# A change to a kernel

A Trainium2 kernel in raw Bass. Each change is traced through the code before it is run; then its result is given, and at the end why.

## The inputs

The reference program's inputs, by name, type and shape:

~~~text
x: float32 [6250, 512]
src: int32 [106250]
dst: int32 [106250]
L0_gnn_Wq: float32 [512, 512]
L0_gnn_bq: float32 [512]
L0_gnn_Wv: float32 [512, 512]
L0_gnn_bv: float32 [512]
L0_gnn_Wg: float32 [512, 512]
L0_gnn_bg: float32 [512]
L0_gnn_gamma: float32 [512]
L0_gnn_beta: float32 [512]
~~~

## The kernel

This version passes the check below. Parts that the changes do not touch are left out, as marked.

~~~python
from contextlib import ExitStack
import numpy as np
import concourse.bass as bass
from concourse import mybir
F32 = mybir.dt.float32
F32R = mybir.dt.float32r
F16 = mybir.dt.float16
BF16 = mybir.dt.bfloat16
I32 = mybir.dt.int32
U32 = mybir.dt.uint32
U16 = mybir.dt.uint16
ALU = mybir.AluOpType
ACT = mybir.ActivationFunctionType
AX = mybir.AxisListType
P = 128
# ... lines 16 to 18 left out
PAIR = 520
# ... lines 20 to 25 left out
def done(n):
    return n + (1 + LEAD)
def freed(n, depth):
    return n + (1 + LEAD - depth)
def build_layer(nc, x, x_turned, src_by_chunk, dst_by_chunk, dst_flat, edges, Wq, bq, Wv, bv, Wg, bg, gamma, beta, out):
    N, D = x.shape
    E = edges
    B = D // P
    TILES = -(-N // P)
# ... lines 35 to 44 left out
    RING = 13
# ... lines 46 to 51 left out
    XT_RING = 4
# ... lines 53 to 72 left out
    assert B == 4 and TAIL and FULL == 48 and out_at(FULL) + 7 < STEPS and qv_at(0) >= -HEAD
    assert 3 * GROUP * HIST_TILES <= COLS and CHUNKS + PER_TILE <= COLS
    assert RING == 9 + PAIRS and RING <= LEAD and PER_TILE % HOT == 0
    table = nc.dram_tensor("scaled_g", [TILES * P, PAIR], F32).ap()
    values = nc.dram_tensor("values", [TILES * P, D], F32).ap()
    combined = nc.dram_tensor("gcn_plus_values", [TILES * P, D], F32).ap()
    own_values = nc.dram_tensor("own_rows_plus_values", [TILES * P, D], F32).ap()
    ctx = ExitStack()
    with ctx:
        def sb(name, shape, dt):
            return ctx.enter_context(nc.sbuf_tensor(name, shape, dt))
        def sem(name):
            return ctx.enter_context(nc.semaphore(name))
        def bank(name):
            return ctx.enter_context(nc.psum_tensor(name, [P, D], F32))
# ... lines 88 to 94 stand in the diff
            pass
        with nc.sbuf_tensor("operands_raw", [P, 8, D], F32) as operands_raw:
            pass
        operands = sb("operands", [P, 8, D], F32R)
        stage = sb("stage", [P, 6, D], F32)
        combine = sb("combine", [P, D], F32)
        bias = sb("bias", [P, 2, D], F32)
        extra_row = sb("extra_row", [P, PAIR], F32)
        extra_hot = sb("extra_hot", [P, P], BF16)
        extra_index = sb("extra_index", [P, 1], U32)
# ... lines 105 to 111 left out
        squares_out = sb("squares_out", [P, D], BF16)[:, :]
# ... lines 113 to 127 left out
        sums = sb("sums", [P, B, 4], F16)
        cs = sb("cs", [P, TILES, 6], F16)
        low_sums = sb("low_sums", [P, 2 * B], F32)
# ... lines 131 to 134 left out
        banks = [bank(f"bank{n}") for n in range(8)]
# ... lines 136 to 147 left out
        bias_raw = nodes[:, 12 * D:13 * D]
        neg = nodes[:, 40 * D:40 * D + COLS]
        degrees = nodes[:, 42 * D:42 * D + P]
        late = 44 * D
# ... lines 152 to 161 left out
        twice_room = pairs[:, :, :].rearrange("p a d -> p (a d)")
        dst_mod2, dst_div2 = (twice_room[:, n * COLS:(n + 1) * COLS].bitcast(BF16).rearrange("p (c two) -> p c two", two=2)
                              for n in range(2))
        hot_room = stage[:, 2:6, :].rearrange("p a d -> p (a d)")
        mod_hot = [hot_room[:, h * GROUP * 64:(h + 1) * GROUP * 64].bitcast(BF16).rearrange("p (c j) -> p c j", j=P)
                   for h in range(2)]
        DIVW = TILES + 1
        div_base = 2 * GROUP * 64
        div_hot = [hot_room[:, div_base + h * GROUP * DIVW // 2:div_base + (h + 1) * GROUP * DIVW // 2]
                   .bitcast(BF16).rearrange("p (c j) -> p c j", j=DIVW) for h in range(2)]
        iota_bf = sb("iota_bf", [P, P], BF16)
# ... lines 173 to 185 stand in the diff
            return max(0, pairs_until(t) - 1) if t < TILES else TILES
        FACTOR_GROUPS = [(0, HIST_TILES, SCALED - 1), (HIST_TILES, 40, SCALED + 7), (40, 45, SCALED + 11), (45, TILES, TILES)]
        def factors_for(n):
            return 1 + sum(n >= b for a, b, t in FACTOR_GROUPS)
        def plain(ap):
            return ap.bitcast(F32)
        def tile_of(ap, t, w=D):
            return ap[:, t * w:(t + 1) * w] if isinstance(t, int) else ap[:, bass.ds(t * w, w)]
        def dram_rows(ap, t, r):
            return ap[t * P:t * P + r, :] if isinstance(t, int) else ap[bass.ds(t * P, r), :]
        def rows_of(t):
            return TAIL if t == FULL else P
        def qv_slot(t):
            return (TILES + t) % XT_RING
        def column(ap, c):
            return ap[:, c:c + 1] if isinstance(c, int) else ap[:, bass.ds(c, 1)]
        s = {}
        for name in (
            "setup_done", "dst_loaded", "src_loaded", "nat_loaded", "bias_loaded", "src_kept",
            "pair_hi", "pair_split", "pair_scaled", "factors_ready", "own_scaled", "squared", "dst_placed", "own_summed", "x_hi", "x_split", "combined_stored",
# ... lines 206 to 212 stand in the diff
            "o_final", "o_scaled2", "dve_chain", "edges_f", "ident_ready", "raw_split",
            "limits_ready", "limits_turned", "ranges_ready",
            "ranges_turned", "schedule_ready", "dst_staged", "bins_used", "bins_ready", "g_x_split",
            "degrees_summed", "dinv_ready", "chunk_hot",
            "extra_ready", "gcn_summed", "v_summed", "spread_step", "extremes_turned",
            "factor_spread", "cs_split", "o_normed", "o_root1", "o_stats2",
            "o_root2", "variance_linked", "factors_linked", "norm_linked", "mix_linked",
            "affine_linked", "o_factors_linked", "g_raw_loaded", "q_raw_loaded", "v_raw_loaded",
        ):
# ... lines 222 to 224 left out
        x_loaded = [sem(f"x_loaded{n}") for n in range(XT_RING)]
# ... lines 226 to 258 left out
        def m_parts(g):
            return operands_f16[:, g % 4, 0:D], operands_f16[:, g % 4, D:2 * D]
        def m_values(g):
            return plain(operands[:, 4 + g % 4, :])
        def turned_parts(slot):
            return turned_banks[slot][:, :].bitcast(F16)
# ... lines 265 to 277 left out
        def _(sp):
            def g_load(t):
                if t - XT_RING >= V_FIRST:
                    sp.wait_ge(s["v_summed"], done(v_nth(t - XT_RING)))
                else:
                    sp.wait_ge(s["g_summed"], freed(t, XT_RING))
                sp.dma_start(operands_raw[:, 4 + t % XT_RING, :], x_turned[t, :, :]).then_inc(g_x_loaded[t % XT_RING], 16)
            def raw_load(raw, weight, arrived):
                sp.dma_start(raw, weight.rearrange("(k p) n -> p k n", p=P)).then_inc(s[arrived], 16)
            sp.dma_start(dst_i, dst_by_chunk).then_inc(s["dst_loaded"], 16)
            for t in range(XT_RING):
                g_load(t)
            raw_load(raws[1], Wq, "q_raw_loaded")
            raw_load(raws[2], Wv, "v_raw_loaded")
# ... lines 292 to 294 left out
            row = lambda v: v.rearrange("(a n) -> a n", a=1).to_broadcast([P, D])
# ... lines 296 to 298 left out
            def table_store(t):
                sp.wait_ge(s["pair_scaled"], t + 1)
                sp.wait_ge(s["pair_split"], t + 1)
                sp.dma_start(dram_rows(table, t, P), pairs[:, t % PAIRS, :]).then_inc(pair_stored[t % PAIRS], 16)
            def x_load(t):
                if t < XT_RING:
                    sp.wait_ge(s["v_summed"], done(v_nth(TILES - XT_RING + t)))
                else:
                    sp.wait_ge(s["q_summed"], freed(t, XT_RING))
                sp.dma_start(operands_raw[:, 4 + qv_slot(t), :], x_turned[t, :, :]).then_inc(x_loaded[t % XT_RING], 16)
            for t in range(0, TILES):
                for n in range(split_until(t - 1), min(split_until(t), TILES)):
                    table_store(n)
                if t + XT_RING < TILES:
                    g_load(t + XT_RING)
                elif t + XT_RING - TILES < QV_RING:
                    x_load(t + XT_RING - TILES)
# ... lines 316 to 367 left out
        def _(pool):
# ... lines 369 to 385 left out
            def pair_scale(n):
                pool.wait_ge(s["factors_ready"], factors_for(n))
                pool.wait_ge(pair_stored[n % PAIRS], n // PAIRS * 16)
                pool.tensor_copy(scale_of(pairs[:, n % PAIRS, :]), column(row_scale, n)).then_inc(s["pair_scaled"], 1)
# ... lines 390 to 396 left out
            def gather_tile(seq):
                at = seq % LAID * PER_TILE
                pool.wait_ge(s["chunk_indexed"], done(seq))
# ... lines 400 to 407 left out
                with pool.If(surplus > 0):
                    first, end = surplus_range(pool, seq)
                    with pool.Fori(first + PER_TILE, end) as c:
# ... lines 411 to 414 left out
                        pool.tensor_scalar(extra_dst[:, :], extra_dst[:, :], float(seq * P), None, ALU.subtract)
                        pool.tensor_copy(extra_index[:, :], column(src_cols, c))\
                            .then_inc(s["extra_indexed"], 1)
                        wait_apart(pool, s["extra_indexed"], had + (1 + LEAD))
                        pool.indirect_dma_start(
                            out=extra_row[:, :], out_offset=None, in_=table,
                            in_offset=bass.IndirectOffsetOnAxis(ap=extra_index[:, :], axis=0)
                        ).then_inc(s["extra_landed"], 16)
                        pool.reg_add(extras_done, extras_done, 1)
            for seq in range(0, TILES):
# ... lines 425 to 444 stand in the diff
            def square(n):
                act.wait_ge(s["g_kept"], done(n))
                act.wait_ge(s["squared"], n)
                act.activation(squares_out, tile_of(nodes, n), ACT.Square, accum_out=column(row_square, n))\
                    .then_inc(s["squared"], 1)
            def pair_hi(n):
                act.wait_ge(s["factors_ready"], factors_for(n))
                act.wait_ge(pair_stored[n % PAIRS], n // PAIRS * 16)
                act.activation(halves(pairs[:, n % PAIRS, :])[0], tile_of(nodes, n), ACT.Copy,
# ... lines 454 to 460 left out
            def v_square(t):
                act.wait_ge(s["v_kept"], done(v_nth(t)))
                if v_nth(t) > 0:
                    act.wait_ge(s["v_squared"], done(v_nth(t) - 1))
# ... lines 465 to 467 left out
                act.activation(squares, v_room(t), ACT.Square, accum_out=column(row_v_square, t))\
                    .then_inc(s["v_squared"], 1)
            def q_rectify(t):
                q = q_tile(t)
                act.wait_ge(s["q_biased"], done(t))
                act.activation(q, q, ACT.Relu).then_inc(s["q_rect"], 1)
            def q_root(t):
                st = stats[:, t % 3, :]
                act.wait_ge(s["q_stats"], done(t))
                act.activation(st[:, 2:3], st[:, 1:2], ACT.Sqrt, bias=ln_eps).then_inc(s["q_root"], 1)
            def q_normalise(t):
                q, st = q_tile(t), stats[:, t % 3, :]
                act.wait_ge(s["q_scaled"], done(t))
                act.wait_ge(s["q_paired"], freed(t, 2))
                if t == 0:
                    for n in range(QV_RING):
                        act.wait_ge(own_stored[n], 16 * len(range(n, EARLY_V, QV_RING)))
                act.activation(q_room(t), q, ACT.Relu, scale=st[:, 3:4], bias=st[:, 4:5],
                               accum_out=column(row_sum, t)).then_inc(s["q_kept"], 1)
            def q_first_half(t):
                act.wait_ge(s["q_kept"], done(t))
# ... lines 489 to 494 stand in the diff
                    act.activation(dinv[:, :], dinv[:, :], ACT.Sqrt).then_inc(s["root_taken"], 1)
                if t + 2 < TILES:
                    g_round(t + 2)
                if t == FULL:
# ... lines 499 to 510 stand in the diff
                if t == 20:
                    act.wait_ge(s["src_kept"], 1)
                if t == 36:
                    act.wait_ge(s["raw_split"], 1 + 2 * B)
                if t == 40:
                    act.wait_ge(s["limits_ready"], 1)
                if t == 47:
                    act.wait_ge(s["ranges_turned"], 1)
                begun, until = pairs_until(t - 1), pairs_until(t)
                for n in range(begun, min(begun + 2, until)):
                    pair_hi(n)
                g_keep(t, t % 2)
                if t > 0:
                    square(t - 1)
                if t > V_FIRST:
                    v_store(t - 1)
                    own_store(t - 1)
# ... lines 528 to 533 stand in the diff
            v_store(FULL)
            own_store(FULL)
            v_square(FULL)
            def lay_out(seq):
                first = act.value_load(column(schedule, seq), min_val=0, max_val=CHUNKS - 1)
                at = seq % LAID * PER_TILE
                if seq >= LAID:
                    act.wait_ge(s["chunk_hot"], done(chunk_number(seq - LAID, PER_TILE - 1)))
                    act.wait_ge(s["dst_placed"], seq - LAID + 1)
                act.copy(dst_slots[:, at:at + PER_TILE], dst_cols[:, bass.ds(first, PER_TILE)])\
                    .then_inc(s["dst_staged"], 1)
                act.copy(index_slots[:, at:at + PER_TILE], src_cols[:, bass.ds(first, PER_TILE)])\
                    .then_inc(s["chunk_indexed"], 1)
# ... lines 547 to 550 left out
            def store_combined(seq):
                act.wait_ge(s["gcn_combined"], done(seq))
                act.dma_start(dram_rows(combined, seq, P), combine[:, 0:D]).then_inc(s["combined_stored"], 16)
# ... lines 554 to 559 left out
            def moments_hi(sweep):
                act.wait_ge(s["scales_set"], 1)
                for b in range(B):
# ... lines 563 to 565 left out
            def o_round(n, slot):
                act.wait_ge(s["o_turned"], done(n))
                act.wait_ge(s["o_products"], freed(n, 2))
                act.copy(operands_f16[:, slot, :], turned_parts(slot)).then_inc(s["o_hi"], 1)
            def o_root(n, j, which):
                st = stats[:, j, :]
                act.wait_ge(s[f"o_stats{which}"], done(n))
                act.activation(operands[:, 5 + n % 2, :], stage[:, 2 + j, :], ACT.Square, bias=st[:, 1:2],
                               accum_out=st[:, 2:3]).then_inc(s[f"o_squared{which}"], 1)
                act.wait_ge(s[f"o_squared{which}"], n + 1)
                act.activation(st[:, 2:3], st[:, 2:3], ACT.Sqrt, bias=ln_eps, scale=1.0 / D)\
                    .then_inc(s[f"o_root{which}"], 1)
            def o_last(n, j, r):
                z = stage[0:r, 2 + j, :]
                act.wait_ge(s["o_final"], done(n))
                act.activation(z, z, ACT.Identity, scale=stats[0:r, j, 3:4], bias=stats[0:r, j, 4:5])\
                    .then_inc(s["o_scaled2"], 1)
                act.wait_ge(s["o_scaled2"], done(n))
                act.dma_start(dram_rows(out, n, r), z).then_inc(o_stored[j], 16)
            for q in range(-HEAD, STEPS + DRAIN):
                seq, k = q // PER_TILE, q % PER_TILE
                if 0 < q < STEPS and seq > 0 and k == 6:
                    store_combined(seq - 1)
# ... lines 589 to 596 stand in the diff
                    if at == 6 and t < V_FIRST:
                        own_store(t)
                    if at == q_event(t, "rectify"):
                        q_rectify(t)
                    if at == q_event(t, "root"):
                        q_root(t)
                    if at == q_event(t, "normalise"):
                        q_normalise(t)
                    if at == q_event(t, "half"):
                        q_first_half(t)
# ... lines 607 to 636 left out
        def _(dve):
# ... lines 638 to 648 left out
            for name in ("g_x_split", "bins_ready", "own_summed", "gcn_combined", "x_split", "q_paired",
# ... lines 650 to 656 left out
            dve.memset(row_sum[:, :], 0.0)
            dve.memset(cs[:, :, 4:6], 1.0)
            dve.wait_ge(s["consts_set"], 3)
            dve.tensor_copy(ident_h[:, :], ident[:, :]).then_inc(s["ident_ready"], 1)
            dve.wait_ge(s["dst_loaded"], 16)
            dve.tensor_copy(dst_cols[:, :], dst_i)
            link(dve.tensor_scalar(mod_i, dst_i, P - 1, None, ALU.bitwise_and))
            link(dve.tensor_scalar(div_i, dst_i, 7, None, ALU.arith_shift_right))
            def repeat_columns(a, b):
                link(dve.tensor_copy(dst_div2[:, a:b, :], div_i[:, a:b].unsqueeze(2).to_broadcast([P, b - a, 2])))
# ... lines 667 to 673 stand in the diff
            down = lambda ap: ap.unsqueeze(2).to_broadcast(wide)
            def factors(a, b):
                square, scale, factor = row_square[:, a:b], row_scale[:, a:b], row_factor[:, a:b]
                dve.wait_ge(s["squared"], b)
                link(dve.tensor_tensor(square, square, dinv[:, a:b], ALU.mult))
                link(dve.tensor_tensor(square, square, dinv[:, a:b], ALU.mult))
                link(dve.tensor_scalar(scale.bitcast(I32), square.bitcast(I32), 24, 23,
                                       ALU.arith_shift_right, ALU.arith_shift_left))
                link(dve.tensor_scalar(scale, scale, 2.0 ** 50, 2.0 ** -60, ALU.mult, ALU.max))
                link(dve.reciprocal(factor, scale))
                dve.tensor_tensor(factor, factor, dinv[:, a:b], ALU.mult).then_inc(s["factors_ready"], 1)
            def pair_split(n):
                pair = pairs[:, n % PAIRS, :]
                hi, lo = halves(pair)
                dve.wait_ge(s["pair_hi"], n + 1)
                dve.scalar_tensor_tensor(lo, tile_of(nodes, n), column(row_factor, n), hi, ALU.mult, ALU.subtract)\
                    .then_inc(s["pair_split"], 1)
            def between_tiles(t):
                if t == 0:
                    repeat_columns(9 * GROUP, COLS)
                if t == 6:
                    dve.wait_ge(s["nat_loaded"], 16)
                    dve.tensor_copy(dst_f, dst_nat).then_inc(s["edges_f"], 1)
                    dve.wait_ge(s["edges_f"], 1)
                if t == 1:
                    dve.wait_ge(s["bias_loaded"], 48)
                    dve.tensor_tensor(bias[:, 1, :], bias[:, 1, :], bias_raw, ALU.add).then_inc(s["bias_summed"], 1)
# ... lines 701 to 707 stand in the diff
                    dve.tensor_copy(degrees, banks[5][:, 0:P]).then_inc(s["degrees_flat"], 1)
                if t == HIST_TILES + 1:
                    dve.wait_ge(s["degrees_turned"], 1)
                    dve.tensor_scalar(dinv[:, :], banks[6][:, 0:TILES], 1.0, 1e-12, ALU.add, ALU.max)                        .then_inc(s["degrees_kept"], 1)
                if t == HIST_TILES + 2:
                    dve.wait_ge(s["root_taken"], 1)
                    dve.reciprocal(dinv[:, :], dinv[:, :]).then_inc(s["dinv_ready"], 1)
                    dve.wait_ge(s["dinv_ready"], 1)
                    dve.tensor_tensor(own_scale[:, :], dinv[:, :], dinv[:, :], ALU.mult).then_inc(s["own_scaled"], 1)
                if t == SCALED - 2:
                    dve.memset(pairs[:, :, D:PAIR], 0.0)
# ... lines 719 to 731 left out
                if t == 32:
                    link(dve.tensor_scalar(small[:, 0:GROUPS], chunk_id, BIG, None, ALU.subtract))
# ... lines 734 to 751 left out
                if t == 41:
                    link(dve.tensor_tensor(col[0:TILES, 1:2], col[0:TILES, 1:2], col[0:TILES, 2:3], ALU.max))
                    dve.tensor_tensor(col[0:TILES, 3:4], col[0:TILES, 1:2], col[0:TILES, 2:3], ALU.subtract)                        .then_inc(s["ranges_ready"], 1)
# ... lines 755 to 759 left out
                    dve.sem_inc(s["setup_done"], 1)
            def bins(b):
                c0, half = b * GROUP, b % 2
                dve.wait_ge(s["bins_used"], freed(b, 2))
                for hot, twice, count, width in ((div_hot[half], dst_div2, GROUP, DIVW), (mod_hot[half], dst_mod2, GROUP, P)):
                    shape = [P, count, width // 2, 2]
                    last = dve.tensor_tensor(
                        hot[:, 0:count, :].rearrange("p c (j two) -> p c j two", two=2),
                        iota_bf[:, 0:width].rearrange("p (j two) -> p j two", two=2).unsqueeze(1).to_broadcast(shape),
# ... lines 769 to 780 stand in the diff
            def v_keep(t):
                nth = v_nth(t)
                dve.wait_ge(v_stored[nth % QV_RING], nth // QV_RING * 16)
                dve.wait_ge(s["v_squared"], freed(nth, QV_RING))
                dve.wait_ge(s["v_summed"], done(nth))
                dve.tensor_tensor(v_room(t), v_bank(t)[:, :], bias[:, 1, :], ALU.add).then_inc(s["v_kept"], 1)
            def own_sum(t):
                if t == V_FIRST:
                    dve.wait_ge(s["own_scaled"], 1)
                nth = v_nth(t)
                dve.wait_ge(own_stored[nth % QV_RING], nth // QV_RING * 16)
                dve.wait_ge(s["g_kept"], done(t))
# ... lines 793 to 800 left out
            def q_variance(t):
                j = t % 3
                link = linked("variance_linked", t, 1)
                dve.wait_ge(s["q_rect"], done(t))
                link(dve.bn_stats(bn_parts[:, j, :], q_tile(t)))
                dve.bn_aggr(stats[:, j, 0:2], bn_parts[:, j, :]).then_inc(s["q_stats"], 1)
            def q_factors(t):
                st = stats[:, t % 3, :]
                link = linked("factors_linked", t, 1)
                dve.wait_ge(s["q_root"], done(t))
# ... lines 811 to 813 left out
            def q_pair(t):
                hi, lo = halves(q_tile(t))
                dve.wait_ge(s["q_hi"], done(t))
                dve.scalar_tensor_tensor(lo, q_room(t), UP, hi, ALU.mult, ALU.subtract).then_inc(s["q_paired"], 1)
            g_split(0)
            g_split(1)
            for t in range(0, TILES):
# ... lines 821 to 832 left out
                if t == FULL:
                    x_split(0)
# ... lines 835 to 843 left out
            def place_in_tile(seq):
                at, laid = seq % 2 * PER_TILE, seq % LAID * PER_TILE
                dve.wait_ge(s["dst_staged"], seq + 1)
                dve.tensor_scalar(dst_in_tile[:, at:at + PER_TILE], dst_slots[:, laid:laid + PER_TILE], float(seq * P), None,
                                  ALU.subtract).then_inc(s["dst_placed"], 1)
            def chunk(seq, k):
                n = chunk_number(seq, k)
                row = row_ring[n % RING]
                if k == 0:
                    if seq == 0:
                        place_in_tile(0)
                        dve.wait_ge(s["v_squared"], done(EARLY_V - 1))
# ... lines 856 to 880 left out
            def spread_extremes():
                dve.wait_ge(s["q_kept"], done(TILES - 1))
                dve.wait_ge(s["v_squared"], done(TILES - 1))
# ... lines 884 to 902 left out
            def reduce_angles():
# ... lines 904 to 908 left out
                link(dve.tensor_scalar(turns, turns, ROUND, None, ALU.subtract))
# ... lines 910 to 915 left out
            def split_angles():
                dve.wait_ge(s["cs_rounded"], 1)
                dve.tensor_scalar(cos_sin_v[:, :], cos_sin[:, :], v_factor, None, ALU.mult)
                dve.scalar_tensor_tensor(cs[:, :, 2:4], pair, UP, cs[:, :, 0:2], ALU.mult, ALU.subtract)\
                    .then_inc(s["cs_split"], 1)
            def m_split(g):
                v_hi, v_lo = m_parts(g)
                dve.wait_ge(s["m_hi"], done(g))
                dve.scalar_tensor_tensor(v_lo, m_values(g), column(cos_sin_v, g % TILES * 2 + g // TILES), v_hi,
                                         ALU.mult, ALU.subtract).then_inc(s["m_split"], 1)
            def moments(sweep):
                dve.wait_ge(s["m_summed"], done(sweep * TILES + FULL))
                dve.wait_ge(s["rows_bias_loaded"], 32)
                if sweep == 0:
                    by_block = lambda ap: ap.rearrange("p (b c) -> p b c", c=2)
                    parts = banks[7][:, 0:8 * B].rearrange("p (b c) -> p b c", c=8)
# ... lines 932 to 938 left out
                for b in range(B):
# ... lines 940 to 949 left out
            def set_scales():
# ... lines 951 to 958 left out
                dve.tensor_tensor(sums[:, :, 2:4], split_sums, sums[:, :, 0:2], ALU.subtract).then_inc(s["scales_set"], 1)
            def moments_lo(sweep):
# ... lines 961 to 964 left out
                for b in range(B):
                    dve.wait_ge(s["moment_hi"], 4 * sweep + b + 1)
                    dve.scalar_tensor_tensor(moments_f16[:, 2 * sweep + 1, b, :], stage[:, 2 + b, :], moment_scale,
                                             moments_f16[:, 2 * sweep, b, :], ALU.mult, ALU.subtract)\
                        .then_inc(s["moment_split"], 1)
            def o_norm(n, slot):
                st = stats[:, 4 + slot, :]
# ... lines 972 to 974 left out
                link(dve.tensor_tensor_reduce(st[:, 0:4].rearrange("p (l c) -> p l c", c=2),
                                              turned_banks[slot][:, 0:4].rearrange("p (l c) -> p l c", c=2),
# ... lines 977 to 980 left out
            def less_mean(link, j, total):
                link(total)
                return dve.tensor_scalar(stats[:, j, 1:2], stats[:, j, 0:1], -1.0 / D, None, ALU.mult)
            def o_mix(n, j):
                z, slot = stage[:, 2 + j, :], n % 2
# ... lines 986 to 993 left out
                link(dve.scalar_tensor_tensor(z, banks[3 + 2 * slot][:, :], stats[:, 4 + slot, 4:5],
                                              z if n < FULL else combine[:, 0:D], ALU.mult, ALU.add))
                total = dve.scalar_tensor_tensor(z, banks[4 + 2 * slot][:, :], stats[:, 4 + slot, 5:6], z,
# ... lines 997 to 1016 left out
            for q in range(-HEAD, STEPS + DRAIN):
                seq, k = q // PER_TILE, q % PER_TILE
                if 0 <= q < STEPS:
                    if k == AHEAD:
                        surplus = surplus_of(dve, seq)
                    chunk(seq, k)
                    if k == PER_TILE - 1:
                        extra_chunks(seq, surplus)
                    if k == 4 and seq > 0:
                        combine_tile(seq - 1)
# ... lines 1027 to 1033 stand in the diff
                    if at == 5 and t < V_FIRST:
                        own_sum(t)
                    if at == q_event(t, "bias"):
                        q_bias(t)
                    if at == q_event(t, "variance"):
                        q_variance(t)
                    if at == q_event(t, "factors"):
                        q_factors(t)
                    if at == q_event(t, "pair"):
                        q_pair(t)
# ... lines 1044 to 1083 left out
        def _(pe):
            for name in ("g_summed", "bins_used", "chunk_summed", "gcn_summed",
                         "v_summed", "q_summed", "m_summed", "o_turned", "o_normed", "o_products"):
                pe.sem_inc(s[name], LEAD)
            pe.sem_inc(s["extra_summed"], LEAD)
            extras_done = pe.alloc_register("pe_extras")
            pe.reg_mov(extras_done, 0)
            def products(out_ap, pairs, start, stop):
                for n, ((a_hi, a_lo), (b_hi, b_lo)) in enumerate(pairs):
                    pe.matmul(out_ap, a_hi, b_hi, start=start and n == 0, stop=False, skip_group_check=True)
                    pe.matmul(out_ap, a_hi, b_lo, start=False, stop=False, skip_group_check=True)
# ... lines 1095 to 1100 stand in the diff
                if t == HIST_TILES + 1:
                    pe.wait_ge(s["degrees_flat"], 1)
                    pe.matmul(banks[6][:, 0:TILES], ident[:, :], degrees[:, 0:TILES],
                              start=True, stop=True, skip_group_check=True).then_inc(s["degrees_turned"], 1)
                if t == 37:
                    pe.wait_ge(s["limits_ready"], 1)
                    pe.matmul(banks[6][0:TILES, 0:P], lim_lo, ident[:, :], start=True, stop=True)
                    pe.matmul(banks[6][0:TILES, P:2 * P], lim_hi, ident[:, :], start=True, stop=True)\
                        .then_inc(s["limits_turned"], 1)
                if t == 42:
                    pe.wait_ge(s["ranges_ready"], 1)
                    pe.matmul(banks[7][0:1, 0:TILES], col[0:TILES, 0:1], ident[0:TILES, 0:TILES], start=True, stop=True)
                    pe.matmul(banks[7][0:1, TILES:2 * TILES], col[0:TILES, 1:2], ident[0:TILES, 0:TILES],
                              start=True, stop=True)
                    pe.matmul(banks[7][0:1, 2 * TILES:3 * TILES], col[0:TILES, 3:4], ident[0:TILES, 0:TILES],
                              start=True, stop=True).then_inc(s["ranges_turned"], 1)
            def bins(b):
                half = b % 2
                pe.wait_ge(s["bins_ready"], done(b))
                for c in range(GROUP):
                    last = pe.matmul(banks[5][:, 0:TILES], mod_hot[half][:, c, :], div_hot[half][:, c, 0:TILES],
# ... lines 1122 to 1136 stand in the diff
                    bins(3 * t)
                g_product(t, n, [2, 3]).then_inc(s["g_summed"], 1)
                if t < HIST_TILES:
                    bins(3 * t + 1)
                    bins(3 * t + 2)
                if t == HIST_TILES - 1:
                    pe.matmul(banks[5][:, 0:P], zero_bf[:, :], zero_bf[:, :], start=False, stop=True,
                              skip_group_check=True).then_inc(s["degrees_summed"], 1)
# ... lines 1145 to 1154 stand in the diff
                g_tile(t, t % 2)
            def chunk(seq, k):
                hi, lo = halves(row_ring[chunk_number(seq, k) % RING])
                if k == 0:
                    pe.wait_ge(s["gcn_combined"], freed(seq, 2))
                    if seq == 0:
                        pe.wait_ge(s["v_kept"], done(EARLY_V - 1))
                pe.wait_ge(s["chunk_hot"], done(chunk_number(seq, k)))
                pe.matmul(gcn_banks[seq % 2][:, :], one_hot[:, k % HOT, :], hi, start=k == 0, stop=False,
                          skip_group_check=True)
                pe.matmul(gcn_banks[seq % 2][:, :], one_hot[:, k % HOT, :], lo, start=False, stop=False,
                          skip_group_check=True).then_inc(s["chunk_summed"], 1)
            def end_tile(seq, surplus):
                with pe.If(surplus > 0):
                    with pe.Fori(0, surplus):
                        had = pe.snap(extras_done)
                        pe.wait_ge(s["extra_ready"], had + 1)
                        hi, lo = halves(extra_row)
                        pe.matmul(gcn_banks[seq % 2][:, :], extra_hot[:, :], hi, start=False, stop=False,
                                  skip_group_check=True)
                        pe.matmul(gcn_banks[seq % 2][:, :], extra_hot[:, :], lo, start=False, stop=False,
                                  skip_group_check=True).then_inc(s["extra_summed"], 1)
                        pe.reg_add(extras_done, extras_done, 1)
                pe.matmul(gcn_banks[seq % 2][:, 0:8], zero_bf[:, :], zero_bf[:, 0:8], start=False, stop=True,
                          skip_group_check=True).then_inc(s["gcn_summed"], 1)
# ... lines 1180 to 1186 stand in the diff
                        pe.wait_ge(s["setup_done"], 1)
                    if t >= QV_RING:
                        pe.wait_ge(s["q_biased"], freed(t, QV_RING))
                        if t < V_FIRST:
                            pe.wait_ge(s["v_kept"], freed(v_nth(t), QV_RING))
                    if t == 0:
                        pe.wait_ge(s["raw_split"], 1 + 2 * B)
                if t >= V_FIRST:
                    if at == 0:
                        x_product(banks[5 + j], slot, [0, 1], 0)
                    if at == 1:
                        x_product(banks[5 + j], slot, [2, 3], 0).then_inc(s["q_summed"], 1)
                    return
                if at == 0:
                    x_product(banks[2 + j], slot, [0, 1], 2)
                if at == 1:
                    x_product(banks[2 + j], slot, [2, 3], 2).then_inc(s["v_summed"], 1)
                if at == 2:
                    x_product(banks[5 + j], slot, [0, 1], 0)
                if at == 3:
                    x_product(banks[5 + j], slot, [2], 0)
                if at == 4:
                    x_product(banks[5 + j], slot, [3], 0).then_inc(s["q_summed"], 1)
# ... lines 1210 to 1219 left out
            def m_products(g, blocks):
# ... lines 1221 to 1226 left out
                for b in blocks:
                    f_b = f[0][:, b * P:(b + 1) * P], f[1][:, b * P:(b + 1) * P]
                    if sweep == 0:
                        for part in f_b:
                            pe.matmul(banks[7][:, 8 * b:8 * b + 6], part, angles, start=False, stop=False,
                                      skip_group_check=True)
                    last = products(banks[3 + b][:, :], [(f_b, v)], False, False)
                return last
            def m_begin(sweep):
# ... lines 1236 to 1243 left out
                if sweep == 0:
                    pe.matmul(banks[7][:, 0:8 * B], zero_bf[:, :], zero_bf[:, 0:8 * B], start=True, stop=False,
                              skip_group_check=True)
                for b in range(B):
                    pe.matmul(banks[3 + b][:, :], zero_bf[:, :], m_parts(sweep * TILES)[0],
                              start=True, stop=False, skip_group_check=True)
            def m_step(sweep, t, at):
# ... lines 1251 to 1253 left out
                if at < 3:
                    last = m_products(g, ([0, 1], [2], [3])[at])
                    if at == 2:
                        last.then_inc(s["m_summed"], 1)
# ... lines 1258 to 1265 left out
            def o_turn(n, slot):
# ... lines 1267 to 1270 left out
                for half, part in enumerate(halves(q_tile(n))):
                    for b in range(B):
                        last = pe.transpose(turned_parts(slot)[:, half * D + b * P:half * D + (b + 1) * P],
                                            part[:, b * P:(b + 1) * P], ident_h[:, :])
                last.then_inc(s["o_turned"], 1)
            def o_pairs(slot, blocks):
                hi, lo = operands_f16[:, slot, 0:D], operands_f16[:, slot, D:2 * D]
                return [(hi[:, b * P:(b + 1) * P], lo[:, b * P:(b + 1) * P]) for b in blocks]
            def o_norms(n, slot, b):
                both = turned_banks[slot]
                (hi, lo), = o_pairs(slot, [b])
                pe.matmul(both[:, 0:4], hi, sums[:, b, :], start=b == 0, stop=False, skip_group_check=True)
                return pe.matmul(both[:, 0:2], lo, sums[:, b, 0:2], start=False, stop=b == B - 1,
                                 skip_group_check=True)
            def o_product(which, slot, blocks):
                pairs = [(f, (moments_f16[:, 2 * which, b, :], moments_f16[:, 2 * which + 1, b, :]))
                         for b, f in zip(blocks, o_pairs(slot, blocks))]
                return products(banks[3 + 2 * slot + which][:, :], pairs, blocks[0] == 0, blocks[-1] == B - 1)
            def out_step(n, at):
                slot = n % 2
                if at == 0:
# ... lines 1292 to 1295 left out
                    for b in (0, 1):
                        o_product(0, slot, [b])
                        o_norms(n, slot, b)
                if at in (1, 2):
                    o_product(0, slot, [at + 1])
                    last = o_norms(n, slot, at + 1)
                    if at == 2:
                        last.then_inc(s["o_normed"], 1)
                if at == 3:
                    o_product(1, slot, [0, 1])
                if at == 4:
                    o_product(1, slot, [2])
                if at == 5:
                    o_product(1, slot, [3]).then_inc(s["o_products"], 1)
# ... lines 1310 to 1371 left out
~~~

## The check

Each version is built for the chip and then run in the instruction-level simulator with its race detector on. The run must end, and the outputs must be finite and agree with the reference within bounds. A version can fail by a data race, a semaphore race, a deadlock, NaN or inf, wrong values, a read of memory that it has not written, or a refusal by the build. The simulator fills memory that was never written with NaN and refuses most reads of bytes that still belong to an earlier tile.

## Change 1, to the kernel above

~~~diff
--- before.py
+++ after.py
@@ -88,7 +88,11 @@
         nodes = sb("nodes", [P, TILES * D], F32)
         with nc.sbuf_tensor("moments_f16", [P, 4, B, D], F16) as moments_f16:
             pass
+        with nc.sbuf_tensor("weights_16", [P, 4, 2, B, D], BF16) as weights_16:
+            pass
         weights = sb("weights", [P, 4, B, D], F32R)
+        with nc.sbuf_tensor("gathered_16", [P, 2 * 9 * PAIR], BF16) as gathered_16:
+            pass
         gathered = sb("gathered", [P, 9 * PAIR], F32R)
         pairs = sb("pairs", [P, PAIRS, PAIR], F32)
         with nc.sbuf_tensor("operands_f16", [P, 8, 2 * D], F16) as operands_f16:
@@ -173,13 +177,17 @@
         zero_bf = sb("zero_bf", [P, P], BF16)
         raws = [nodes[:, (32 + n * B) * D:(32 + (n + 1) * B) * D].rearrange("p (k n) -> p k n", n=D)
                 for n in range(3)]
-        g_hi, g_lo = (gathered[:, n * B * D:(n + 1) * B * D].rearrange("p (b d) -> p b d", d=D) for n in range(2))
+        g_hi = gathered[:, 0:B * D].rearrange("p (b d) -> p b d", d=D)
+        g_hi_16, g_lo_16 = (gathered_16[:, n * B * D:(n + 1) * B * D].rearrange("p (b d) -> p b d", d=D) for n in (2, 3))
         row_ring = [gathered[:, n * PAIR:(n + 1) * PAIR].bitcast(F32) for n in range(RING - PAIRS)]
         row_ring += [pairs[:, n, :] for n in range(PAIRS)]
         def halves(row):
             return row[:, 0:D // 2].bitcast(F16), row[:, D // 2:D].bitcast(F16)
         def scale_of(row):
             return row[:, D:D + 1]
+        def x_16(slot):
+            both = operands_f16[:, 4 + slot, :].bitcast(BF16)
+            return both[:, D:2 * D], both[:, 0:D]
         def pairs_until(t):
             return 0 if t < SCALED else min(t - 3, 10 * (t - SCALED + 1) // 3) if t < TILES else TILES
         def split_until(t):
@@ -206,7 +214,7 @@
             "combine_loaded", "m_split", "v_kept", "q_biased", "rows_bias_loaded",
             "moment_split", "colsum_ready", "colsum_turned", "scale_ready", "scale_spread", "scales_set", "bg_squared", "o_turned", "consts_set", "bias_summed", "degrees_flat", "degrees_turned", "chunk_indexed", "extra_indexed", "extra_staged",
             "chunk_summed", "extra_landed", "extra_summed", "raw_rounded",
-            "g_summed", "g_x_hi", "g_kept", "degrees_kept", "root_taken",
+            "g_summed", "g_x_hi", "g_x_16", "raw_16", "x_16", "g_kept", "degrees_kept", "root_taken",
             "gcn_combined", "q_summed", "q_rect", "q_stats", "q_root", "q_scaled",
             "q_kept", "q_hi", "q_paired", "v_squared", "angle_ready", "cos_sin_ready", "m_summed", "m_hi", "moment_ready",
             "moment_hi", "cs_rounded", "o_products", "o_hi", "o_norm_ready", "o_stats1", "o_squared1", "o_squared2",
@@ -425,20 +433,29 @@
                 gather_tile(seq)
         @block.scalar
         def _(act):
-            for name in ("chunk_indexed", "g_x_hi", "g_kept", "q_rect", "q_root", "x_hi", "q_hi", "v_squared",
+            for name in ("chunk_indexed", "g_x_16", "x_16", "g_x_hi", "g_x_16", "raw_16", "x_16", "g_kept", "q_rect", "q_root", "x_hi", "q_hi", "v_squared",
                          "q_kept", "m_hi", "o_hi", "o_root1", "o_root2", "o_scaled2"):
                 act.sem_inc(s[name], LEAD)
             def round_weight(n, name, hi):
                 act.wait_ge(s[name], 16)
                 act.copy(hi, raws[n]).then_inc(s["raw_rounded"], 1)
+            def narrow_weight(n, hi_16):
+                act.copy(hi_16, raws[n]).then_inc(s["raw_16"], 1)
             act.dma_start(raws[0], Wg.rearrange("(k p) n -> p k n", p=P)).then_inc(s["g_raw_loaded"], 16)
             round_weight(0, "g_raw_loaded", g_hi)
+            narrow_weight(0, g_hi_16)
             def g_round(t):
                 act.wait_ge(g_x_loaded[t % XT_RING], t // XT_RING * 16 + 16)
                 act.copy(operands[:, t % XT_RING, :], operands_raw[:, 4 + t % XT_RING, :]).then_inc(s["g_x_hi"], 1)
             def x_round(t):
                 act.wait_ge(x_loaded[t % XT_RING], t // XT_RING * 16 + 16)
                 act.copy(operands[:, qv_slot(t), :], operands_raw[:, 4 + qv_slot(t), :]).then_inc(s["x_hi"], 1)
+            def g_narrow(t):
+                act.wait_ge(s["g_x_split"], done(t))
+                act.copy(x_16(t % XT_RING)[0], plain(operands[:, t % XT_RING, :])).then_inc(s["g_x_16"], 1)
+            def x_narrow(t):
+                act.wait_ge(s["x_split"], done(t))
+                act.copy(x_16(qv_slot(t))[0], plain(operands[:, qv_slot(t), :])).then_inc(s["x_16"], 1)
             def g_keep(t, n):
                 act.wait_ge(s["g_summed"], done(t))
                 act.copy(tile_of(nodes, t), banks[3 + n][:, :]).then_inc(s["g_kept"], 1)
@@ -489,6 +506,8 @@
                 act.activation(halves(q_tile(t))[0], q_room(t), ACT.Copy, scale=UP).then_inc(s["q_hi"], 1)
             g_round(0)
             g_round(1)
+            g_narrow(0)
+            g_narrow(1)
             for t in range(0, TILES):
                 if t == HIST_TILES + 2:
                     act.wait_ge(s["degrees_kept"], 1)
@@ -499,12 +518,14 @@
                     x_round(0)
                 if t == 2:
                     round_weight(1, "q_raw_loaded", weights[:, 0, :, :])
+                    narrow_weight(1, weights_16[:, 1, 0, :, :])
                 if t == 3:
                     act.wait_ge(s["bias_loaded"], 48)
                     act.activation(one_hot[:, 0:4, :].rearrange("p a n -> p (a n)"), bias_raw, ACT.Square,
                                    accum_out=column(row_v_square, TILES)).then_inc(s["bg_squared"], 1)
                 if t == 4:
                     round_weight(2, "v_raw_loaded", weights[:, 2, :, :])
+                    narrow_weight(2, weights_16[:, 3, 0, :, :])
                 if t == 12:
                     act.wait_ge(s["bias_summed"], 1)
                     act.wait_ge(s["bg_squared"], 1)
@@ -528,6 +549,9 @@
                     v_square(t - 1)
                 for n in range(min(begun + 2, until), until):
                     pair_hi(n)
+                if t + 2 < TILES:
+                    g_narrow(t + 2)
+            x_narrow(0)
             square(FULL)
             for n in range(pairs_until(TILES - 1), TILES):
                 pair_hi(n)
@@ -589,8 +613,10 @@
                 if 0 < q < STEPS and k == LAY_OUT and seq + LAID - 2 < TILES:
                     lay_out(seq + LAID - 2)
                 for t, at in in_flight(qv_at, TILES, q):
-                    if at == 1 and t + 1 < TILES:
+                    if at == 0 and t + 1 < TILES:
                         x_round(t + 1)
+                    if at == 2 and t + 1 < TILES:
+                        x_narrow(t + 1)
                     if at == 5 and t < V_FIRST:
                         v_store(t)
                         v_square(t)
@@ -667,7 +693,7 @@
                 link(dve.tensor_copy(dst_mod2[:, a:b, :], mod_i[:, a:b].unsqueeze(2).to_broadcast([P, b - a, 2])))
             repeat_columns(0, 9 * GROUP)
             dve.wait_ge(s["raw_rounded"], 1)
-            dve.tensor_tensor(g_lo, raws[0], plain(g_hi), ALU.subtract).then_inc(s["raw_split"], 1)
+            dve.tensor_tensor(g_lo_16, raws[0], plain(g_hi), ALU.subtract).then_inc(s["raw_split"], 1)
             nat = dst_f.rearrange("p (g e) -> p g e", e=P)
             wide = [P, TILES, GROUPS]
             across = lambda ap: ap.unsqueeze(1).to_broadcast(wide)
@@ -701,7 +727,7 @@
                 if 3 <= t < 3 + 4 * B and t % 2:
                     n, b = 1 + (t - 3) // (2 * B), (t - 3) // 2 % B
                     dve.wait_ge(s["raw_rounded"], n + 1)
-                    dve.tensor_tensor(weights[:, 2 * n - 1, b, :], raws[n][:, b, :], plain(weights[:, 2 * n - 2, b, :]),
+                    dve.tensor_tensor(weights_16[:, 2 * n - 1, 1, b, :], raws[n][:, b, :], plain(weights[:, 2 * n - 2, b, :]),
                                       ALU.subtract).then_inc(s["raw_split"], 1)
                 if t == HIST_TILES:
                     dve.wait_ge(s["degrees_summed"], 1)
@@ -769,12 +795,12 @@
                         twice[:, c0:c0 + count, :].unsqueeze(2).to_broadcast(shape), ALU.is_equal)
                 last.then_inc(s["bins_ready"], 1)
             def g_split(t):
-                rest, raw = operands[:, 4 + t % XT_RING, :], operands_raw[:, 4 + t % XT_RING, :]
+                rest, raw = x_16(t % XT_RING)[1], operands_raw[:, 4 + t % XT_RING, :]
                 dve.wait_ge(s["g_x_hi"], done(t))
                 dve.tensor_tensor(rest, raw, plain(operands[:, t % XT_RING, :]), ALU.subtract)\
                     .then_inc(s["g_x_split"], 1)
             def x_split(t):
-                rest, raw = operands[:, 4 + qv_slot(t), :], operands_raw[:, 4 + qv_slot(t), :]
+                rest, raw = x_16(qv_slot(t))[1], operands_raw[:, 4 + qv_slot(t), :]
                 dve.wait_ge(s["x_hi"], done(t))
                 dve.tensor_tensor(rest, raw, plain(operands[:, qv_slot(t), :]), ALU.subtract)\
                     .then_inc(s["x_split"], 1)
@@ -1027,7 +1053,7 @@
                 if q == STEPS:
                     combine_tile(FULL)
                 for t, at in in_flight(qv_at, TILES, q):
-                    if at == 2 and t + 1 < TILES:
+                    if at == 1 and t + 1 < TILES:
                         x_split(t + 1)
                     if at == 4 and t < V_FIRST:
                         v_keep(t)
@@ -1095,6 +1121,15 @@
                     last = pe.matmul(out_ap, a_lo, b_hi, start=False, stop=stop and n == len(pairs) - 1,
                                      skip_group_check=True)
                 return last
+            def node_products(out_ap, slot, blocks, weight):
+                hi, lo = x_16(slot)
+                cut = lambda ap, b: ap[:, b * P:(b + 1) * P]
+                for b in blocks:
+                    w, w_hi, w_lo = weight(b)
+                    pe.matmul(out_ap, cut(operands[:, slot, :], b), w, start=b == 0, stop=False, skip_group_check=True)
+                    pe.matmul(out_ap, cut(hi, b), w_lo, start=False, stop=False, skip_group_check=True)
+                    last = pe.matmul(out_ap, cut(lo, b), w_hi, start=False, stop=b == B - 1, skip_group_check=True)
+                return last
             pe.wait_ge(s["consts_set"], 3)
             pe.wait_ge(s["ident_ready"], 3)
             def between_tiles(t):
@@ -1122,15 +1157,14 @@
                                      start=False, stop=False, skip_group_check=True)
                 last.then_inc(s["bins_used"], 1)
             def g_product(t, n, blocks):
-                pairs = [((operands[:, t % XT_RING, b * P:(b + 1) * P], operands[:, 4 + t % XT_RING, b * P:(b + 1) * P]),
-                          (g_hi[:, b, :], g_lo[:, b, :])) for b in blocks]
-                return products(banks[3 + n][:, :], pairs, blocks[0] == 0, blocks[-1] == B - 1)
+                return node_products(banks[3 + n][:, :], t % XT_RING, blocks,
+                                     lambda b: (g_hi[:, b, :], g_hi_16[:, b, :], g_lo_16[:, b, :]))
             def x_product(bank_, slot, blocks, which):
-                pairs = [((operands[:, slot, b * P:(b + 1) * P], operands[:, 4 + slot, b * P:(b + 1) * P]),
-                          (weights[:, which, b, :], weights[:, which + 1, b, :])) for b in blocks]
-                return products(bank_[:, :], pairs, blocks[0] == 0, blocks[-1] == B - 1)
+                return node_products(bank_[:, :], slot, blocks,
+                                     lambda b: (weights[:, which, b, :], weights_16[:, which + 1, 0, b, :],
+                                                weights_16[:, which + 1, 1, b, :]))
             def g_tile(t, n):
-                pe.wait_ge(s["g_x_split"], done(t))
+                pe.wait_ge(s["g_x_16"], done(t))
                 pe.wait_ge(s["g_kept"], freed(t, 2))
                 g_product(t, n, [0, 1])
                 if t < HIST_TILES:
@@ -1145,10 +1179,12 @@
                 between_tiles(t)
                 if t >= V_FIRST:
                     if t == V_FIRST:
+                        pe.wait_ge(s["raw_16"], 3)
                         pe.wait_ge(s["raw_split"], 1 + 2 * B)
                     pe.wait_ge(s["v_kept"], freed(v_nth(t), 2))
                     x_product(v_bank(t), t % XT_RING, range(B), 2).then_inc(s["v_summed"], 1)
             pe.wait_ge(s["raw_split"], 1)
+            pe.wait_ge(s["raw_16"], 1)
             pe.matmul(banks[5][:, 0:P], zero_bf[:, :], zero_bf[:, :], start=True, stop=False,
                       skip_group_check=True)
             for t in range(0, TILES):
@@ -1180,7 +1216,7 @@
             def qv_step(t, at):
                 j, slot = t % QV_RING, qv_slot(t)
                 if at == 0:
-                    pe.wait_ge(s["x_split"], done(t))
+                    pe.wait_ge(s["x_16"], done(t))
                     if t == 1:
                         pe.wait_ge(s["g_kept"], done(FULL))
                     if t == 2:
~~~

### Trace

**Step 1. Hunks in order.**
- Allocation: `weights_16` (BF16) opens and closes over the bytes of `weights`, and `gathered_16` over `gathered`.
- Views: `g_hi` stays F32R. `g_hi_16, g_lo_16` are quarters 2 and 3 of `gathered_16`. `x_16(slot)` splits operand slot 4+slot into two BF16 halves.
- Semaphores `g_x_16`, `raw_16` and `x_16` are added to the names.
- Scalar engine: the LEAD list grows. `narrow_weight`, `g_narrow` and `x_narrow` are added, with call sites at the weights, before and inside the tile loop, after it, and in the q loop. `x_round` moves from at==1 to at==0.
- Vector engine: `g_lo`, the weight remainders and the x remainders become BF16. `x_split` moves from at==2 to at==1.
- Tensor engine: `node_products` replaces `products` for the node products. `g_tile` and `qv_step` wait on `g_x_16` and `x_16` in place of the split semaphores. Waits `raw_16 >= 1` and `raw_16 >= 3` are added.

**Step 2. Do the overlays match in size?**
`weights_16` takes 4·2·4·512·2 = 32768 bytes per partition, and `weights` takes 4·4·512·4 = 32768. `gathered_16` takes 2·9·520·2 = 18720, and `gathered` takes 9·520·4 = 18720. No space is added.

`g_hi` covers bytes 0 to 8191. Quarter 2 begins at element 4096, which is byte 8192, and quarter 3 ends at byte 16384, so they are disjoint from `g_hi` and inside 18720. In `weights_16[:, 1, 0]` and `[:, 1, 1]`, the two 4096-byte halves lie exactly over `weights[:, 1]`. That row formerly held the F32R remainder, and `node_products` no longer reads it under the old name.

**Step 3. Is the in-place split sound?**
`g_split(0)` reads `operands_raw[:, 4, :]` (bytes 0 to 2047 of the slot) and writes `x_16(0)[1]`, which is `both[:, 0:D]`, bytes 0 to 1023. Element i is written at byte 2i and read at byte 4i, so the write never passes the read. The Trainium skill gives `tensor_tensor` no two-port mode, so no second half is streamed ahead. The high copy then goes to bytes 1024 to 2047, and `act.wait_ge(s["g_x_split"], done(t))` puts it after the split has read the raw data. That line closes it, provided the LEAD on `g_x_split` is single; the vector list shows it once in the printed part.

**Step 4. Are the new matmuls legal?**
Each one pairs F32R with F32R or BF16 with BF16, into an fp32 bank of 512 columns. The start flag is set only for block 0's first product, and stop for block 3's last. The dropped term structure is hi·hi + hi·lo + lo·hi, as before. Nothing here is refused.

**Step 5. What do the new semaphores start at?**
The list reads `"chunk_indexed", "g_x_16", "x_16", "g_x_hi", "g_x_16", "raw_16", "x_16", ...`, and the body is `act.sem_inc(s[name], LEAD)`. `g_x_16` occurs twice and `x_16` twice, so each starts at 2·LEAD. `raw_16` occurs once and starts at LEAD.

The value of LEAD is on an unprinted line, but `RING <= LEAD` and `RING = 13` give LEAD ≥ 13. Could the waits allow for this? `done(n)` returns `n + (1 + LEAD)`, which allows for one LEAD only. The `raw_16` waits are plain 1 and 3, which allow for none.

**Step 6. First trip, with LEAD = 13 as the smallest case.**
The tensor engine runs `pe.wait_ge(s["raw_split"], 1)`. It is met when the vector engine has written `g_lo_16`, which itself follows `raw_rounded >= 1`. Next, `pe.wait_ge(s["raw_16"], 1)` sees 13 from the initial increment and passes without any `narrow_weight`.

In `g_tile(0, 0)`, `pe.wait_ge(s["g_x_16"], done(0))` needs 14. The two initial increments give 26, so it passes without any `g_narrow`. `g_kept` with `freed(0, 2)` needs 12 and has 13.

So `g_product(0, 0, [0, 1])` issues. It reads `operands[:, 0, 0:128]`, `x_16(0)` and `g_hi_16`.

**Step 7. What orders those reads against their writers?**
The scalar queue is `round_weight(0)`, `narrow_weight(0)`, `g_round(0)`, `g_round(1)`, `g_narrow(0)`. Only `round_weight(0)` lies behind `raw_split >= 1`.
- `narrow_weight(0)` writes `g_hi_16` and starts about when the vector subtract does. Nothing makes the tensor engine await it.
- `g_round(0)` writes `operands[:, 0, :]` after that.
- `g_split(0)` on the vector engine follows the `raw_split` instruction and writes `x_16(0)[1]`.
- `g_narrow(0)` comes later still.

The old wait on `g_x_split` covered `g_x_hi` through the split. It has been removed from the tensor queue, and its replacement is already satisfied. The matmul reads and these writes touch the same SBUF bytes with no order between them.

**Step 8. Middle and last trips.**
With LEAD = 13 the initial 26 meets `done(t)` for t = 0 to 12. At t = 20 the wait needs 34, and 26 plus 8 narrows reaches it, so the tensor engine may run 13 tiles early. `g_kept` bounds it only through its own `g_summed`, which the early matmuls also increment.

The release chain breaks too: `g_summed` lets `g_load(t + 4)` overwrite a slot that the scalar and vector engines may still be reading. For `qv_step`, `x_16` shows the same excess, so tile 48 (needing 62) passes at 36 narrows instead of 49. `raw_16 >= 3` at `V_FIRST` is likewise already met by 13, though by then other waits probably cover the copies.

**Step 9. Is there a deadlock or a semaphore race instead?**
The excess makes the waits on `g_x_16`, `x_16` and `raw_16` easier, so it causes no deadlock. The moved `x_round(t + 1)` at step 0 and `x_split` at step 1 precede `x_narrow` at step 2, and the tensor engine's next wait comes at that tile's own step 0; the offsets in `qv_at` are unprinted. All increments of the three names come from the scalar engine, so no second engine competes to meet a wait.

**Step 10. Weighing.**
Unordered SBUF accesses between the tensor engine and both the scalar and vector engines arise at the very first node product, on any schedule, because no wait links them. The early matmul may also read `operands[:, 0, :]` while it is still unwritten, giving NaN or an unwritten read; that depends on timing and is the rival outcome. The missing order is certain, so the forecast is a data race reported by the detector.

Verdict before the run: it fails with a data race (chance of passing: 3 in 100).

### Result

The version failed with a data race.

~~~text
RaceCondition: Single-core race (core 0)
READ(operands) without proper synchronization with prior op WRITE(operands) which is Activation instruction #4, but this READ is only synchronized with Activation instructions through #2.
Prior Instruction I-8046 : ACT TensorCopy wait:S[g_x_loaded0]>=16 out=[dt.float32r@operands_set:[[4096, 128], [1, 512]]] in=[dt.float32@operands_raw_set+2048:[[4096, 128], [1, 512]]]  update:S[g_x_hi]++1
Current Instruction I-19859 :  PE Matmult wait:S[g_kept]>=17 out=[dt.float32@bank3_set:[[512, 128], [1, 512]]] in=[dt.float32r@gathered_set:[[4680, 128], [1, 512]], dt.float32r@operands_set:[[4096, 128], [1, 128]]] start_tensor_calc=True stop_tensor_calc=False tile_size=(128, 128) tile_position=(0, 0) 
~~~

## Trying a fix

Step 5 found it. The matmul's `S[g_kept]>=17` is `freed(0, 2)`, so LEAD is 18: `done(0)` is 19, while `g_x_16` starts at 36. The unordered write is `g_round(0)`, signalling `g_x_hi`. `x_16` needs one LEAD; `raw_16`, with plain waits, needs none.

~~~diff
--- before.py
+++ after.py
@@ -434,5 +434,5 @@
         @block.scalar
         def _(act):
-            for name in ("chunk_indexed", "g_x_16", "x_16", "g_x_hi", "g_x_16", "raw_16", "x_16", "g_kept", "q_rect", "q_root", "x_hi", "q_hi", "v_squared",
+            for name in ("chunk_indexed", "g_x_16", "x_16", "g_x_hi", "g_kept", "q_rect", "q_root", "x_hi", "q_hi", "v_squared",
                          "q_kept", "m_hi", "o_hi", "o_root1", "o_root2", "o_scaled2"):
                 act.sem_inc(s[name], LEAD)
~~~

`g_x_16` and `x_16` now start at 18, so `done(t)` requires narrow t + 1, which itself follows the round and split. `raw_16` starts at 0, so its waits for 1 and 3 count real copies. Waits that passed freely can now block, but each narrow follows its split in the printed order. The left-out steps of `qv_at` and the moved rounds remain the risk of a hidden second fault. Chance of passing: 88 in 100.

The patched version passed the check.

The run confirms that one LEAD on `g_x_16` and `x_16` and none on `raw_16` clears the race; the patched version was not run on a chip. The patch cures the fault, adds no order beyond what the change intended, and gives up no part of it. The three counts went in one patch, so none is proven alone. The forecast's "narrow t + 1" is the increment's ordinal: the call is `g_narrow(t)`. No other printed place needs mending.

## Why change 1 failed

The deciding rule is the code's: `done(n)` allows for one LEAD, and the plain counts of `raw_16` allow for none. Before the change, `pe.wait_ge(s["g_x_split"], done(t))` ordered the first product's read behind the split and, through it, behind the round. A chip could be harmed too: the Trainium skill's overview says engines are unsynchronized and order only through semaphores, so the matmul can read stale operands (not run).

The trace in hindsight. The forecast was right, by the right cause: step 5 found the doubled names and steps 6 and 7 the unordered first product.

Step 8 is false in "the tensor engine may run 13 tiles early" and "`g_kept` bounds it only through its own `g_summed`". From tile 2 on, `freed(t, 2)` needs `g_keep(t - 2)`, queued behind `g_narrow(t - 1)` on the strict-FIFO scalar engine, so at most tile t's own narrow, with the split that it waits for, can be missing; before tile 1, narrows 0 and 1. Step 8 also goes too far in "the scalar and vector engines may still be reading": `g_round(t)` is queued ahead of `g_keep(t - 2)`, so from tile 2 on the scalar engine's round has finished reading the raw data in the slot that `g_load(t + 4)` overwrites. Step 6 lists too few reads: `operands[:, 0, 0:128]` is what the first matmul reads, while blocks 0 and 1 together read columns 0 to 255, and `g_hi` and `g_lo_16` are read as well.

LEAD 13 was a lower bound; the message gives 18. Step 8's "probably" on `raw_16 >= 3` was a guess.

To carry over. When a change adds semaphores to a list that pre-increments each by a lead, count every name's occurrences and compare the starting value with its waits: once for waits by `done(n)` or `freed(n, depth)`, not at all for plain counts.
